# A change to a kernel

A Trainium2 kernel in raw Bass. Each change is traced through the code before it is run; then its result is given, and at the end why.

## The inputs

From the reference program:

~~~python
kernel_name = 'mk_conv_attn_hybrid_d4_conv_nhwc384_r4_58aba1'
~~~

The reference program's inputs, by name, type and shape:

~~~text
x: float32 [8, 16, 16, 96]
L0_conv_w1: float32 [16, 9, 8, 12, 12, 2]
L0_conv_b1: float32 [16, 9, 8, 12, 2]
L0_conv_norm1_w: float32 [96]
L0_conv_norm1_b: float32 [96]
L0_conv_norm2_w: float32 [96]
L0_conv_norm2_b: float32 [96]
L0_conv_mlp_w1: float32 [96, 384]
L0_conv_mlp_b1: float32 [384]
L0_conv_mlp_w2: float32 [384, 96]
L0_conv_mlp_b2: float32 [96]
L1_conv_n1_g: float32 [96]
L1_conv_n1_b: float32 [96]
L1_conv_w_in: float32 [96, 192]
L1_conv_b_in: float32 [192]
L1_conv_k_conv: float32 [3, 3, 1, 192]
L1_conv_on_g: float32 [192]
L1_conv_on_b: float32 [192]
L1_conv_w_out: float32 [192, 96]
L1_conv_b_out: float32 [96]
L1_conv_n2_g: float32 [96]
L1_conv_n2_b: float32 [96]
L1_conv_w1: float32 [96, 384]
L1_conv_b1: float32 [384]
L1_conv_w2: float32 [384, 96]
L1_conv_b2: float32 [96]
L2_attn_w_attn: float32 [96, 288]
L2_attn_w_proj: float32 [96, 96]
L2_ffn_W1: float32 [384, 96]
L2_ffn_b1: float32 [384]
L2_ffn_W2: float32 [96, 384]
L2_ffn_b2: float32 [96]
L3_attn_W_qkv: float32 [96, 288]
L3_attn_W_proj: float32 [96, 96]
L3_attn_b_proj: float32 [96]
L3_ffn_gate_w: float32 [96, 4]
L3_ffn_gate_b: float32 [4]
L3_ffn_w1: float32 [4, 96, 384]
L3_ffn_b1: float32 [4, 384]
L3_ffn_w2: float32 [4, 384, 96]
L3_ffn_b2: float32 [4, 96]
~~~

## The kernel

This version passes the check below. Parts that the changes do not touch are left out, as marked.

~~~python
from contextlib import ExitStack
import numpy as np
import concourse.bass as bass
from concourse import mybir
F32 = mybir.dt.float32
F32R = mybir.dt.float32r
I32 = mybir.dt.int32
BF16 = mybir.dt.bfloat16
ALU = mybir.AluOpType
ACT = mybir.ActivationFunctionType
AX = mybir.AxisListType
B, HH, WW, C = 8, 16, 16, 96
P = 128
TOK = HH * WW
HALVES = TOK // P
# ... lines 16 to 18 left out
CN = IMGS * TOK
# ... lines 20 to 26 left out
GR = GB * BS
# ... lines 28 to 36 left out
KT = 2
KP = len(KEPT) // KT
# ... lines 39 to 44 left out
IMG = PW * (HH + 1)
LEAD = PW + 1
TAPS = [(dy, dx) for dy in (-1, 0, 1) for dx in (-1, 0, 1)]
PE_TAPS = 4
NH, HD = 6, 16
# ... lines 50 to 55 stand in the diff
QG = 5
G1, G2 = HID // QG, C // QG
QB, QEPS = 128.0, 1e-5
QIMGS = QG * (B // QG)
NE = 4
LN_EPS = 1e-5
# ... lines 62 to 68 stand in the diff
        out[name] = (at, at + w)
        at += w
    return out, at
def chunks_of(l):
# ... lines 73 to 75 left out
CONV_DVE = [("update", L0B, 0), ("moments", L1A, 0), ("scale", L1A, 0), ("update", L0B, 1),
            ("moments", L1A, 1), ("scale", L1A, 1), ("update", L0B, 2), ("moments", L1A, 2),
            ("scale", L1A, 2), ("update", L0B, 3), ("moments", L1A, 3), ("scale", L1A, 3),
# ... lines 79 to 83 left out
            ("moments", L1M, 0), ("scale", L1M, 0), ("taps", "m3", 4), ("taps", "m3", 5),
            ("taps", "m3", 6), ("taps", "m3", 7), ("taps", "m3", 8), ("moments", L1M, 1),
            ("taps", "s1", 4), ("taps", "s1", 5), ("scale", L1M, 1), ("update", L1A, 0),
            ("taps", "s1", 6), ("taps", "s1", 7), ("taps", "s1", 8), ("moments", L1B, 0),
            ("update", L1A, 1), ("moments", L1B, 1), ("scale", L1B, 0), ("moments", L1M, 2),
            ("scale", L1B, 1), ("scale", L1M, 2), ("moments", L1M, 3), ("scale", L1M, 3),
            ("update", L1A, 2), ("moments", L1B, 2), ("update", L1A, 3), ("moments", L1B, 3),
            ("scale", L1B, 2), ("scale", L1B, 3), ("update", L1B, 0), ("moments", A2, 0),
            ("scale", A2, 0), ("update", L1B, 1), ("moments", A2, 1), ("scale", A2, 1),
            ("update", L1B, 2), ("moments", A2, 2), ("scale", A2, 2), ("update", L1B, 3),
            ("moments", A2, 3), ("scale", A2, 3)]
CONV_PE = [("turn", L0B, 1), ("up", 0, 0), ("turn", L0B, 2), ("up", 0, 1), ("down", 0, 0),
# ... lines 96 to 99 left out
           ("mix", 0), ("taps", "m3"), ("mix", 1), ("turn_m", 0), ("taps", "s1"), ("loc", "m3"),
           ("loc", "m2"), ("wout", 0), ("turn_m", 1), ("wout", 1), ("loc", "s1"), ("mix", 2),
           ("mix", 3), ("turn", L1B, 1), ("turn_m", 2), ("turn", L1B, 0), ("turn_m", 3),
# ... lines 103 to 106 left out
        ("turn", L1B, 2): 10, "scores": 10}
LN_SEQ = [(l, c) for l in (L0A, L0B) for c in range(CHUNKS)]
LN_SEQ += [x[1:] for x in CONV_DVE if x[0] == "moments"]
SLOTS = [(0, 0), (0, 3), (0, 1), (0, 2), (1, 3), (1, 0), (1, 1), (1, 2)]
# ... lines 111 to 117 stand in the diff
            ("clip", 0): (35, 36), "qgelu": 36, "qdown": 42, ("qmax", 1): (42, 42), ("gamma_max", 1): 45,
            ("gamma_spread", 1): 47, ("clip", 1): (47, 47), "norm2": 49, "scale2": 50, "turn2": 52},
         1: {"turn": 27, "qup": 28, ("qmax", 0): (30, 30), ("gamma_max", 0): 33, ("gamma_spread", 0): 34,
            ("clip", 0): (34, 35), "qgelu": 35, "qdown": 38, ("qmax", 1): (38, 38), ("gamma_max", 1): 39,
# ... lines 122 to 126 left out
def side_bank(what, x, s):
# ... lines 128 to 131 left out
    if what == "gamma_max" and s % QSTEPS == 1:
        return 2
    if what == "gamma_spread" and s % QSTEPS == 0:
        return 7
    return 7 if what in ("down", "turn", "gate_scores") else 6
def quad_at(s, r, lag):
    i = s // QSTEPS - lag
    return i if s % QSTEPS == r and 0 <= i < NQ else None
def stream():
    hooks = {}
    def at(step, *what):
        hooks.setdefault(step, []).append(what)
    at(O["own"], "turn", A2, CHUNKS - 1)
    for j, (a, c) in enumerate(SLOTS):
        base = NI * j
# ... lines 147 to 154 stand in the diff
        at(base + O["proj"], "proj", j)
        at(base + O["norm"], "norm", nxt, c)
        at(base + O["scale"], "scale", nxt, c)
        if nxt != F2:
            at(base + O["turn"], "turn", nxt, c)
        if nxt == MO:
            for what in ("gate_scores", "gate_share", "gate_rank", "gate_norm"):
                at(base + O[what], what, c)
        if nxt == F2:
            chain = CHAIN[c]
            at(base + chain["turn"], "turn", F2, c)
            for k in range(HT):
                at(base + chain["qup"], "qup", c, k)
            n_images = dict(chunks_of(F2))[c] // HALVES
            for n in range(2):
                if n:
                    at(base + chain["qgelu"], "qgelu", c)
                    at(base + chain["qdown"], "qdown", c)
                for im in range(n_images):
                    at(base + chain["qmax", n][im], "qmax", n, c, im)
                for what in ("gamma_max", "gamma_spread"):
                    at(base + chain[what, n], what, n, c)
                for im in range(n_images):
                    at(base + chain["clip", n][im], "clip", n, c, im)
            at(base + chain["norm2"], "norm", A3, c)
            at(base + chain["scale2"], "scale", A3, c)
            at(base + chain["turn2"], "turn", A3, c)
    for e in range(NE):
        at(O["split_w"] + e, "split_w", e)
    for i in range(NE * CHUNKS):
        if i % NE == 0:
            at(STEPS + O["eup"] + 2 * i + O["split_x"], "split_x", i // NE)
        at(STEPS + O["eup"] + 2 * i, "eup", i)
        at(STEPS + O["edown"] + 2 * i, "edown", i)
    return [(s, hooks.get(s, [])) for s in range(max(hooks) + 1)]
LN_SEQ += [h[1:] for _, hooks in stream() for h in hooks if h[0] == "norm"]
GAMMA_SEQ = [h[1:] for _, hooks in stream() for h in hooks if h[0] == "gamma_max"]
LN_NO = {k: n + 1 for n, k in enumerate(LN_SEQ)}
GROUP = {"s": (0, 1), "t": (2, 3, 4, 5)}
def plan_banks():
# ... lines 195 to 219 left out
    for w in CONV_PE:
# ... lines 221 to 226 left out
        elif w[0] == "mix":
            for ho in range(HALVES):
                use((6 if w[1] == 3 else 2) + ho, "mix", w[1], ho)
# ... lines 230 to 241 left out
    for what, k in QKV_BANK.items():
        use(k, what, 0)
    for s, hooks in stream():
        for h in range(2):
            i = quad_at(s, 2 * h, 0)
            if i is not None:
                use_group("s", i, h)
# ... lines 249 to 255 stand in the diff
        if i is not None:
            use_group("t", i)
        for what, *x in hooks:
            if what == "qkv":
                for part, k in QKV_BANK.items():
                    use(k, part, *x)
            if what in ("turn", "turn_o", "turn_n", "qup", "gamma_max", "gamma_spread", "qdown", "gate_scores"):
                use(side_bank(what, x, s), what, *x)
            if what == "proj":
# ... lines 265 to 280 left out
def hybrid_kernel(nc, a, out):
    uses = plan_banks()
    ctx = ExitStack()
    with ctx:
        def sb(name, shape, dt=F32):
            return ctx.enter_context(nc.sbuf_tensor(name, shape, dt))
        def sem(name):
            return ctx.enter_context(nc.semaphore(name))
# ... lines 289 to 291 left out
        at_b, wb = spots(CONST_B)
        const_a, const_b = sb("const_a", [P, wa]), sb("const_b", [P, wb])
        ca = lambda n: const_a[:, at_a[n][0]:at_a[n][1]]
        cb = lambda n: const_b[:, at_b[n][0]:at_b[n][1]]
        ident = ca("ident")
        nmask, krow = ca("nmask"), ca("krow")
        dft = ca("dft").rearrange("p (h n) -> p h n", h=HALVES)
        idft = cb("idft").rearrange("p (k t) -> p k t", k=KT)
        mix = cb("mix").rearrange("p (h t) -> p h t", h=HALVES)
        ident_b, mask_b = sb("ident_b", [P, P], BF16), sb("mask_b", [P, P], BF16)
# ... lines 302 to 307 stand in the diff
        mlp_w1 = [sb(f"mlp_w1_{m}", [P, HID]) for m in range(2)]
        mlp_b1 = [sb(f"mlp_b1_{m}", [P, HT]) for m in range(2)]
        mlp_w2 = [sb(f"mlp_w2_{m}", [P, HT, C]) for m in range(2)]
        bias_row = {l: sb(f"bias_row{l}", [P, C]) for l in (L0B, L1B, F2)}
# ... lines 312 to 330 left out
        normed_t = [sb(f"normed_t{i}", [P, B * TOK]) for i in range(2)]
# ... lines 332 to 334 left out
        arena = sb("arena", [P, 24192])
        class Arena:
            def __init__(self):
                self.at = 0
            def __call__(self, shape, rows=P):
                n = int(np.prod(shape))
                assert self.at + n <= 24192, self.at + n
                v = arena[0:rows, self.at:self.at + n]
# ... lines 343 to 363 left out
        q_t, k_t = ar([2, QT_W]), ar([2, QT_W])
        probs_t = ar([2, STRIPS, 384])
        o_raw = ar([2, QT_W])
# ... lines 367 to 373 left out
        ar.at = max(ar.at, conv_end)
# ... lines 375 to 377 left out
        ar.at = max(ar.at, spec_end)
# ... lines 379 to 387 left out
        top_bits = sb("top_bits", [P, CN], I32)
        bank_filled = [sem(f"bank{i}_filled") for i in range(8)]
        bank_drained = [sem(f"bank{i}_drained") for i in range(8)]
        group_filled = {g: sem(f"group_{g}_filled") for g in GROUP}
        group_drained = {g: sem(f"group_{g}_drained") for g in GROUP}
        x_loaded = [sem(f"x_loaded{c}") for c in range(CHUNKS)]
        const_a_loaded, const_b_loaded = sem("const_a_loaded"), sem("const_b_loaded")
        block_w_loaded = [sem(f"block_w{g}_loaded") for g in range(2)]
        n1_loaded = sem("n1_loaded")
        l0_loaded, l1_loaded, l2_loaded, l3_loaded = (sem(f"l{i}_loaded") for i in range(4))
        q_loaded, stored = sem("q_loaded"), sem("stored")
        stats_ready, moments_ready = sem("stats_ready"), sem("moments_ready")
        eps_added = sem("eps_added")
        rstd_ready, normed_ready = sem("rstd_ready"), sem("normed_ready")
        gap_zero, spec_folded = sem("gap_zero"), sem("spec_folded")
        spec_w_zero, spec_w_rows = sem("spec_w0_zero"), sem("spec_w0_rows")
        spec_w_negated = [sem(f"spec_w{g}_negated") for g in range(2)]
        gain_ready, dc_ready = sem("gain_ready"), sem("dc_ready")
        spec_x_dve = sem("spec_x_dve")
        x_plus_xs, bias_added = sem("x_plus_xs"), sem("bias_added")
        idle_ready = sem("idle_ready")
        ones_ready, bf_ready = sem("ones_ready"), sem("bf_ready")
        sign_summed, sign_centred, sign_ready = sem("sign_summed"), sem("sign_centred"), sem("sign_ready")
        diag_ready, pad_zero, conv_step = sem("diag_ready"), sem("pad_zero"), sem("conv_step")
        kcol_loaded, mixed_rows, o_rows = sem("kcol_loaded"), sem("mixed_rows"), sem("o_rows")
        v_zero, v_pad_ready = sem("v_zero"), sem("v_pad_ready")
        w_heads_zero, w_heads_ready = sem("w_heads_zero"), sem("w_heads_ready")
# ... lines 415 to 420 stand in the diff
        x_split, w_split = sem("x_split"), sem("w_split")
        gate_step, gate_exp_ready = sem("gate_step"), sem("gate_exp_ready")
        def pe_bank(pe, *key):
            k, n, after = uses[key]
# ... lines 425 to 436 left out
        def group_landed(eng, *key):
            g, n, _ = uses[key]
            eng.wait_ge(group_drained[g], n + 1)
        def read_bank(eng, *key):
            k, n, _ = uses[key]
            eng.wait_ge(bank_filled[k], n + 1)
            return bank[k], bank_drained[k]
        def wait_normed(eng, l, c):
            eng.wait_ge(normed_ready, LN_NO[l, c])
        def landed(eng, *key):
            k, n, _ = uses[key]
            eng.wait_ge(bank_drained[k], n + 1)
        tok = lambda t, n=P: slice(P * t, P * t + n)
# ... lines 450 to 473 left out
        def spec_copies(g, b):
            rows = slice(0, 64 + GR)
            return (spec_x[rows, g, :, :, b].rearrange("p q n -> p n q"), bank[b][rows, POS * g:POS * g + POS],
                    block_gain[rows, g, :])
        def spec_pair(g, n, b, images=IMGS):
            rows = slice(0, 64 + GR)
# ... lines 480 to 498 left out
        def _(sp):
# ... lines 500 to 543 left out
            sp.dma_start(e_b2[:, :, :].rearrange("p e c -> p (e c)"),
                         a["L3_ffn_b2"].rearrange("(o e) c -> o (e c)", o=1).broadcast_to([P, NE * C])).then_inc(l3_loaded, 16)
# ... lines 546 to 550 left out
        def _(pe):
# ... lines 552 to 557 left out
            def keep_warm(n, *key):
                ps, _ = pe_bank(pe, *key)
# ... lines 560 to 716 left out
            def qkv(what, j):
# ... lines 718 to 728 left out
                elif what == "qkb":
                    for k in range(2):
                        for im in range(IMGS):
                            mm = nc.tensor.matmul(ps[64 * im:64 * im + 64, TOK * k:TOK * k + TOK],
                                                  w_heads[:, a, k, 4:6, :].rearrange("p h d -> p (h d)"),
                                                  normed_t[l % 2][:, ctok(c, TOK * im + TOK)][:, TOK * im:],
# ... lines 735 to 740 left out
            for what in QKV_BANK:
                qkv(what, 0)
            for s, hooks in stream():
                for h in range(2):
                    i = quad_at(s, 2 * h, 0)
                    if i is None:
                        continue
                    j, col0, heads = quad_of(i)
                    if s == 0:
                        warm = pe_group(pe, "s", 0, 0)[0]
                        for _ in range(WARM["scores"]):
# ... lines 752 to 756 left out
                    banks = pe_group(pe, "s", i, h)
                    for q0, n in ((0, P), (P, TOK)):
                        for e in range(2):
                            rows = slice(64 * h + 32 * e, 64 * h + 32 * e + 32)
                            nc.tensor.matmul(banks[e][:, q0:q0 + n], q_t[rows, j % 2, col0 + q0:col0 + q0 + P],
                                             k_t[rows, j % 2, col0:col0 + n], start=not q0, stop=False)
                    for e in range(2):
                        nc.tensor.matmul(banks[e][:, tok(0)], ident_b[:, :], mask_b[:, :], start=False, stop=False)
                        mm = nc.tensor.matmul(banks[e][:, tok(2)], ident_b[:, :], mask_b[:, :], start=False, stop=True)
                    mm.then_inc(group_filled["s"], 1)
                i = quad_at(s, 1, 1)
                if i is not None:
                    group_landed(pe, "s", i, 1)
                    ps, filled = pe_bank(pe, "nmax_t", i)
# ... lines 771 to 782 stand in the diff
                            mm = nc.tensor.matmul(ps[32 * r:32 * r + 32, P * k:TOK],
                                                  v_sb[:, CT * SLOTS[j][1] + HALVES * im + k, h, :],
                                                  probs_t[:, i % 2, r, TOK * k:TOK + P * k], start=(k == 0), stop=(k == 1))
                    mm.then_inc(filled, 1)
                i = quad_at(s, 3, 1)
                if i is not None:
                    j, col0, heads = quad_of(i)
                    landed(pe, "nmax_t", i)
                    banks = pe_group(pe, "t", i)
# ... lines 792 to 803 stand in the diff
                        for part in QKV_BANK:
                            qkv(part, *x)
                    if what == "turn_o":
                        j, g = x
                        for n in ((2,) if g else (0, 1)):
                            landed(pe, "o", QUADS * j + n)
                        ps, filled = pe_bank(pe, what, j, g)
                        for t in range(2 if g else CT):
                            half, im = divmod(t, IMGS)
                            at = CT + t if g else HALVES * im + half
                            mm = nc.tensor.transpose(ps[:, tok(t)], o_raw[:, j % 2, tok(at)], ident)
                        mm.then_inc(filled, 1)
                    if what == "turn_n":
                        j, = x
                        for g in range(2):
                            landed(pe, "turn_o", j, g)
                        ps, filled = pe_bank(pe, what, j)
                        for t in range(CT):
                            im, half = divmod(t, HALVES)
                            mm = nc.tensor.transpose(ps[0:C, tok(t)], o_norm[:, j % 2, IMGS * half + im, :], ident)
                        mm.then_inc(filled, 1)
                    if what == "proj":
                        j, = x
                        landed(pe, "turn_n", j)
                        pe.wait_ge(o_rows, 2)
                        ps, filled = pe_bank(pe, "down", j)
                        for t in range(CT):
                            mm = nc.tensor.matmul(ps[:, C * t:C * t + C], o_t[:, j % 2, tok(t)],
# ... lines 832 to 853 left out
                    if what == "gamma_spread":
                        k, _ = gamma_no(*x)
# ... lines 856 to 901 left out
        def _(act):
            def turned(l, c, width=CT):
                ps, drained = read_bank(act, "turn", l, c)
                dst = normed_t[l % 2][0:C, ctok(c, P * width)]
                if l in affine:
                    g, b = affine[l]
                    nc.scalar.activation(dst, ps[0:C, 0:P * width], ACT.Identity, bias=b[:, :],
                                         scale=g[:, :]).then_inc(drained, 1)
                else:
                    nc.scalar.activation(dst, ps[0:C, 0:P * width], ACT.Copy).then_inc(drained, 1)
# ... lines 912 to 914 left out
            for v in pad:
                nc.scalar.activation(v, idle_w[:, 0:1].broadcast_to([P, v.shape[-1]]), ACT.Copy).then_inc(pad_zero, 1)
            act.wait_ge(const_a_loaded, 16)
            act.wait_ge(gain_ready, 2)
            for b in SPEC_ACT:
# ... lines 920 to 925 left out
                for im in range(IMGS):
                    _, drained = read_bank(act, "dft", b + im)
                    dst, src, gain = spec_pair(1, GB - 1, b + im, 1)
                    nc.scalar.activation(dst, src, ACT.Identity, scale=gain).then_inc(drained, 1)
            act.wait_ge(block_w_loaded[0], 16)
            dst, src = spec_w_copy(0)
            nc.scalar.activation(dst, src, ACT.Copy, scale=-1.0).then_inc(spec_w_negated[0], 1)
            def spec_back(k):
                ps, drained = read_bank(act, "spec_t", k, 0)
                nc.scalar.activation(spec_ot[:, k, 0:OH, :].rearrange("p o m -> p (o m)"),
                                     ps[0:KROWS, 0:64 * OH], ACT.Copy).then_inc(drained, 1)
            for n in range(0, SBANKS, 2):
                if n == SBANKS - 1:
                    spec_back(0)
                ps, drained = read_bank(act, "spec", n)
# ... lines 941 to 947 left out
            for j, h in ((0, 0), (1, 0), (1, 1), (2, 0), (2, 1)):
                ps, drained = read_bank(act, "inv", 2 * j + h)
                nc.scalar.activation(inv_out(h, j), inv_bank(ps, j), ACT.Copy).then_inc(drained, 1)
            act.wait_ge(l0_loaded, 16 * L0_DMAS)
            turned(L0B, 0)
            for what, *args in CONV_PE:
                x = args[0] if args else None
                if what == "up":
                    m, c = args
                    for k in range(HT):
                        ps, drained = read_bank(act, "up", m, c, k)
# ... lines 959 to 964 left out
                elif what == "win":
# ... lines 966 to 968 left out
                    ps, drained = read_bank(act, "win", x, 0)
# ... lines 970 to 974 left out
                    ps, drained = read_bank(act, "win", x, 1)
# ... lines 976 to 979 left out
                elif what == "loc":
                    ps, drained = read_bank(act, "loc", x)
                    n = int(x[1])
                    for im in range(IMGS):
                        if x[0] == "m":
                            src = ps[:, tok(HALVES * im, HALVES * P)].rearrange("p (h c) -> p h c", h=HALVES)
                            last = nc.scalar.activation(loc[:, :, IMGS * n + im, 0:P], src, ACT.Copy)
                        else:
                            src = ps[:, tok(HALVES * im, HALVES * P)].rearrange("p (h k c) -> p h k c",
                                                                               h=HALVES, k=2)
                            b = 2 * IMGS * n + im
                            last = nc.scalar.activation(loc[:, :, b:b + IMGS + 1:IMGS, P:INNER], src, ACT.Copy)
                    last.then_inc(drained, 1)
                elif what == "turn_m":
                    for k in range(2):
                        ps, drained = read_bank(act, "turn_m", x, k)
                        nc.scalar.activation(mixed_t[k][0:C, ctok(x)], ps[0:C, :], ACT.Identity,
                                             bias=on_b[:, k:k + 1], scale=on_g[:, k:k + 1]).then_inc(drained, 1)
            def qkv(j):
                a, c = SLOTS[j]
                ps, drained = read_bank(act, "qa", j)
                nc.scalar.activation(q_t[:, j % 2, 0:CN], ps[:, :], ACT.Copy).then_inc(drained, 1)
                ps, drained = read_bank(act, "ka", j)
                nc.scalar.activation(k_t[:, j % 2, 0:CN], ps[:, :], ACT.Identity, bias=krow).then_inc(drained, 1)
                ps, drained = read_bank(act, "qkb", j)
                nc.scalar.activation(q_t[:, j % 2, CN:QT_W], ps[:, 0:TOK], ACT.Copy)
                nc.scalar.activation(k_t[:, j % 2, CN:QT_W], ps[:, TOK:CN], ACT.Identity, bias=krow).then_inc(drained, 1)
                ps, drained = read_bank(act, "v", j)
                if j == 0:
                    act.wait_ge(v_pad_ready, 1)
                nc.scalar.activation(v_sb[:, CT * c:CT * c + CT].rearrange("p t h d -> p (t h) d")[:, :, 0:HD],
# ... lines 1011 to 1016 stand in the diff
                    nc.scalar.activation(probs_t[:, i % 2], psum[:, 2:2 + STRIPS, 0:384], ACT.Exp
                                         ).then_inc(group_drained["t"], 1)
# ... lines 1019 to 1029 stand in the diff
                        nc.scalar.activation(o_t[0:C, j % 2, :], ps[0:C, :], ACT.Copy).then_inc(drained, 1)
                    if what == "turn":
                        l, c = x
                        turned(l, c, dict(chunks_of(l))[c])
                    if what == "qup":
                        c, k = x
                        n = TOK * len(images(c))
                        ps, drained = read_bank(act, what, c, k)
                        nc.scalar.activation(qy1[:, k, 0:n], ps[:, 0:n], ACT.Identity,
                                             bias=qb1[:, k:k + 1]).then_inc(drained, 1)
                    if what == "qgelu":
                        for im, b in enumerate(images(*x)):
                            act.wait_ge(qclip, b + 1)
                            nc.scalar.activation(qh[:, :, tok(HALVES * im, TOK)], qy1[:, :, tok(HALVES * im, TOK)],
                                                 ACT.Gelu, scale=qscale[:, 0, 0, b:b + 1]).then_inc(qh_ready, 1)
# ... lines 1045 to 1049 left out
                    if what == "eup":
                        i, = x
                        for k in range(HT):
                            ps, drained = read_bank(act, what, i, k)
# ... lines 1054 to 1056 left out
        def _(dve):
# ... lines 1058 to 1081 left out
            def norm(l, c, src):
# ... lines 1083 to 1088 left out
            def update(l, c):
                ps, drained = read_bank(dve, "down", l, c)
# ... lines 1091 to 1106 left out
            def mean_signs():
                ps, drained = read_bank(dve, "sign_means")
                nc.vector.tensor_scalar(qmean[:, 0, :], ps[:, 0:QG], 1.0 / (G1 * C), None, ALU.mult)
                nc.vector.tensor_scalar(qmean[:, 1, :], ps[:, QG:2 * QG], 1.0 / (G2 * HID), None,
                                        ALU.mult).then_inc(drained, 1)
# ... lines 1112 to 1122 left out
            for c in range(CHUNKS):
# ... lines 1124 to 1127 left out
                if c == 1:
# ... lines 1129 to 1131 left out
                    nc.vector.tensor_tensor(block_gain[:, :, :], nmask.unsqueeze(1).broadcast_to(every),
                                            n1[:, 0].unsqueeze(2).broadcast_to(every), ALU.mult).then_inc(gain_ready, 1)
# ... lines 1134 to 1138 left out
            for b in SPEC_DVE:
                ps, drained = read_bank(dve, "dft", b)
# ... lines 1141 to 1150 left out
            nc.vector.tensor_scalar(v, v, -1.0, None, ALU.mult).then_inc(spec_w_negated[1], 1)
# ... lines 1152 to 1156 left out
            def spec_back(k):
                ps, drained = read_bank(dve, "spec_t", k, 1)
                nc.vector.tensor_copy(spec_ot[:, k, OH:BS, :].rearrange("p o m -> p (o m)"),
                                      ps[0:KROWS, 0:64 * OH]).then_inc(drained, 1)
            for n in range(1, SBANKS, 2):
                ps, drained = read_bank(dve, "spec", n)
# ... lines 1163 to 1170 left out
            ps, drained = read_bank(dve, "inv", 1)
# ... lines 1172 to 1180 left out
            def conv_tap(u, n):
                k, first = int(u[0] == "s"), IMGS * int(u[1])
                dy, dx = TAPS[n]
                for im in range(IMGS):
                    dst = conv[k][:, first + im, :].rearrange("p (y x) -> p y x", x=WW)
                    src = window(k, first + im, dy, dx)
                    if n == PE_TAPS:
                        ps, drained = read_bank(dve, "taps", u, im)
                        nc.vector.scalar_tensor_tensor(dst, src, kcol[k][:, n:n + 1],
                                                       ps[:, 0:TOK].rearrange("p (y x) -> p y x", x=WW),
                                                       ALU.mult, ALU.add).then_inc(drained, 1)
# ... lines 1192 to 1196 left out
                    nc.vector.scalar_tensor_tensor(dst, src, kcol[k][:, n:n + 1], dst,
                                                   ALU.mult, ALU.add).then_inc(conv_step, 1)
            def mixed_tile(c):
                banks = [bank[uses["mix", c, ho][0]] for ho in range(HALVES)]
                return lambda t: banks[t % HALVES][:, INNER * (t // HALVES):INNER * (t // HALVES) + INNER]
            for what, *x in CONV_DVE:
# ... lines 1203 to 1214 left out
                if what == "scale":
                    l, c = x
                    scaled(l, c, mixed_tile(c) if l == L1M else x_tile(c))
                    if l == L1M:
                        dve.wait_ge(normed_ready, LN_NO[L1M, c])
                        for ho in range(HALVES):
                            dve.sem_inc(bank_drained[uses["mix", c, ho][0]], 1)
# ... lines 1222 to 1227 left out
            def split(hi, lo, v, done, n):
# ... lines 1229 to 1235 left out
                nc.vector.tensor_scalar(top, v.bitcast(I32), -4096, None, ALU.bitwise_and).then_inc(done, 1)
# ... lines 1237 to 1239 left out
            def gate_scores(c):
                sc, g1 = score[:, CT * c:CT * c + CT, :], gate1[:, CT * c:CT * c + CT]
                ps, drained = read_bank(dve, "gate_scores", c)
# ... lines 1243 to 1259 left out
            def gate_rank(c):
                sc, g1, gt, ge, gr, spread = gate_views(c)
                pairs = lambda v: v.rearrange("p t (i j) -> p t i j", i=NE)
                rank = lambda k: cb("rank")[:, NE * NE * k:NE * NE * (k + 1)].unsqueeze(1).broadcast_to(
# ... lines 1264 to 1282 left out
            for s, hooks in stream():
# ... lines 1284 to 1293 left out
                if i is not None:
                    j, col0, _ = quad_of(i)
                    ps, drained = read_bank(dve, "nmax_t", i)
                    v = q_t[:, j % 2, col0:col0 + TOK]
                    nc.vector.tensor_tensor(v, ps[:, 0:TOK], v, ALU.add).then_inc(drained, 1)
                for what, *x in hooks:
                    if what == "turn_o":
                        j, g = x
                        ps, drained = read_bank(dve, what, j, g)
# ... lines 1303 to 1311 left out
                    if what == "proj":
                        j, = x
                        a, c = SLOTS[j]
                        ps, drained = read_bank(dve, "down", j)
# ... lines 1316 to 1325 left out
                    if what == "qmax":
# ... lines 1327 to 1330 left out
                        elif im == 0:
                            w = HALVES * len(images(c))
                            ps, drained = read_bank(dve, "qdown", c)
# ... lines 1334 to 1342 left out
                    if what == "gamma_max":
                        k, _ = gamma_no(*x)
                        w = len(images(x[1]))
                        ps, drained = read_bank(dve, what, *x)
# ... lines 1347 to 1352 left out
                        nc.vector.tensor_scalar(qdiag[0:w, k, IMGS:IMGS + w], ident[0:w, 0:w], qmax1[0:w, k:k + 1], CLIP / QB,
                                                ALU.mult, ALU.mult).then_inc(qchain, 1)
                        dve.wait_ge(qchain, 4 * k + 3)
                        nc.vector.tensor_scalar(qdiag[0:w, k, 0:w], ident[0:w, 0:w], qrec[0:w, k:k + 1], QB,
                                                ALU.mult, ALU.mult).then_inc(qchain, 1)
                    if what == "gamma_spread":
                        n, c = x
                        w = len(images(c))
                        ps, drained = read_bank(dve, what, n, c)
                        scales = qscale[:, n, :, IMGS * c:IMGS * c + w]
                        nc.vector.tensor_copy(scales[:, 0:2], ps[:, 0:2 * w].rearrange("p (k b) -> p k b", k=2))
                        nc.vector.tensor_scalar(scales[:, 2], ps[:, w:2 * w], -1.0, None, ALU.mult).then_inc(drained, 1)
                        landed(dve, what, n, c)
                    if what == "clip":
                        n, c, im = x
                        b = images(c)[im]
                        scale, top, low = (qscale[:, n, k, b:b + 1] for k in range(3))
# ... lines 1370 to 1372 left out
                        else:
# ... lines 1374 to 1376 left out
                            nc.vector.scalar_tensor_tensor(xt, v, scale, xt, ALU.mult, ALU.add).then_inc(qclip2, 1)
# ... lines 1378 to 1397 left out
                    if what == "edown":
# ... lines 1399 to 1407 left out
                        ps, drained = read_bank(dve, what, i)
# ... lines 1409 to 1417 left out
        def _(pool):
# ... lines 1419 to 1439 left out
            def head_columns():
# ... lines 1441 to 1444 left out
                for i in range(2):
                    for k, scale in enumerate((HD ** -0.5, 1.0)):
                        nc.gpsimd.tensor_scalar(w_heads[0:C, i, k, :, 0:HD],
                                                w_qkv[i][0:C, C * k:C * k + C].rearrange("p (h d) -> p h d", d=HD),
                                                scale, None, ALU.mult).then_inc(w_heads_ready, 1)
# ... lines 1450 to 1465 left out
            nc.gpsimd.memset(gap[0:1, 0:TILES:HALVES, :, 0:GB], float(TOK) ** 0.5).then_inc(gap_zero, 1)
# ... lines 1467 to 1488 left out
            pool.wait_ge(spec_folded, 3)
            for v in PADDED[len(normed_t):]:
                nc.gpsimd.memset(v[C:P], 0.0).then_inc(pad_rows, 1)
            pool.wait_ge(pad_rows, len(PADDED))
            pool.wait_ge(const_b_loaded, 16)
            nc.gpsimd.tensor_copy(ident_b[:, :], ident).then_inc(bf_ready, 1)
            nc.gpsimd.tensor_copy(mask_b[:, :], cb("mask")).then_inc(bf_ready, 1)
            pool.wait_ge(l0_loaded, 16 * L0_DMAS)
            for c in range(CHUNKS):
                add_bias(L0B, c)
            for n in range(SBANKS):
                landed(pool, "spec", n)
            pool.wait_ge(kcol_loaded, 16)
            for k in range(2):
                for n in range(PE_TAPS):
                    nc.gpsimd.tensor_scalar(tap_diag[:, k, n, :], ident, kcol[k][:, n:n + 1], None,
                                            ALU.mult).then_inc(diag_ready, 1)
# ... lines 1506 to 1514 left out
            landed(pool, "down", L1A, CHUNKS - 1)
            pool.wait_ge(rstd_ready, LN_NO[A2, CHUNKS - 1])
            nc.gpsimd.memset(o_t[C:P], 0.0).then_inc(o_rows, 1)
            pool.wait_ge(o_rows, 1)
# ... lines 1519 to 1525 stand in the diff
                        bias_after(*x)
                    if what == "gate_norm":
                        c, = x
                        t, no = slice(CT * c, CT * c + CT), MOE_CHUNKS.index(c)
                        pool.wait_ge(gate_step, GATE_STEPS * (no + 1))
                        for e in range(NE):
# ... lines 1532 to 1534 left out
                            nc.gpsimd.tensor_tensor(dst, e_b2[:, e, :].unsqueeze(1).broadcast_to([P, CT, C]),
                                                    gates[:, t, e:e + 1].broadcast_to([P, CT, C]),
                                                    ALU.mult).then_inc(bias_sum_step, 1)
# ... lines 1538 to 1541 left out
def constants():
    f = np.float64
    at_a, wa = spots(CONST_A)
    at_b, wb = spots(CONST_B)
    ca, cb = np.zeros((P, wa), f), np.zeros((P, wb), f)
    y, x = np.divmod(np.arange(TOK), WW)
    kh, kw = np.array(FREQS).T
    angle = 2 * np.pi * (np.outer(y, kh) / HH + np.outer(x, kw) / WW)
    norm = float(TOK) ** -0.5
    dft = np.concatenate([np.cos(angle), -np.sin(angle)], 1) * norm
    twice = np.where((kw == 0) | (kw == WW // 2), 1.0, 2.0)
    idft = np.stack([np.cos(angle) * twice * norm, -np.sin(angle) * twice * norm], 2)
    back = idft[:, NF:].copy()
    for n in range(0, NF, HH // 2):
        back[:, n, 1] = idft[:, n, 0]
    back = back.reshape(TOK, 2 * KP * KT).T
    near = lambda d: 0.25 * 0.4 * 0.6 ** np.abs(d) * np.where(d == 0, 2.0, 1.0)
    dy, dx = y[:, None] - y[None, :], x[:, None] - x[None, :]
    mixer = np.eye(TOK) + near(dx) * (dy == 0) + near(dy) * (dx == 0)
    cut = lambda m, at, n: m[:, at[n][0]:at[n][1]]
    cut(ca, at_a, "ident")[:] = np.eye(P)
    for g in range(2):
        for n in range(GB):
            cut(ca, at_a, "nmask")[64 * g + BS * n:64 * g + BS * n + BS, n] = 1
    for n in range(GB):
        cut(ca, at_a, "nmask")[GR + n, n] = 1
    cut(ca, at_a, "krow")[HD::32] = 1
# ... lines 1569 to 1574 stand in the diff
    cut(cb, at_b, "mix")[:] = mixer.reshape(HALVES, P, TOK).transpose(1, 0, 2).reshape(P, -1)
    return {"const_a": ca.astype(np.float32), "const_b": cb.astype(np.float32)}
def laid_out(inputs):
    a = dict(inputs)
    kh, kw = np.array(FREQS).T
    w = np.asarray(a.pop("L0_conv_w1"))[kh, kw].transpose(1, 2, 0, 3, 4).reshape(2, GR, POS * BINS)
    b = np.asarray(a.pop("L0_conv_b1"))[kh, kw].transpose(1, 0, 2, 3).reshape(2, GB, POS * BINS)
    a["spec_w0"] = np.concatenate([w[0], b[0]]).reshape(GR + GB, POS, BINS)
    turned = w[1].reshape(GR, POS, BS, 2)[..., ::-1].reshape(GR, POS * BINS)
    a["spec_w1"] = np.concatenate([w[1], b[1], np.zeros((64 - GR - GB, POS * BINS), w.dtype), turned]
                                  ).reshape(64 + GR, POS, BINS)
    a["qw1_t"] = np.asarray(a.pop("L2_ffn_W1")).T
    a["qw2_t"] = np.asarray(a.pop("L2_ffn_W2")).T.reshape(HT, P, C).transpose(1, 0, 2)
    n1 = np.zeros((P, 2, 2), np.float32)
    for k, name in enumerate(("L0_conv_norm1_w", "L0_conv_norm1_b")):
        v = np.asarray(a.pop(name)).reshape(2, GR).T
# ... lines 1591 to 1594 left out
    w, b = np.asarray(a.pop("L1_conv_w_out")), np.asarray(a.pop("L1_conv_b_out"))
    a["w_out"] = np.zeros((P, 2, C), np.float32)
    a["w_out"][0:C] = w.reshape(2, C, C).transpose(1, 0, 2)
    a["w_out"][C, 1] = b
    a["w_proj"] = np.zeros((P, 2, C), np.float32)
    for i, name in enumerate(("L2_attn_w_proj", "L3_attn_W_proj")):
        a["w_proj"][0:C, i] = np.asarray(a.pop(name))
    a["w_proj"][C, 1] = np.asarray(a.pop("L3_attn_b_proj"))
    k_conv = np.asarray(a.pop("L1_conv_k_conv")).reshape(9, INNER).T
    a["kcol"] = np.stack([k_conv[0:P], np.concatenate([k_conv[P:], k_conv[P:]])], 1)
    a["x"] = np.asarray(a["x"]).reshape(TILES, P, C).transpose(1, 0, 2)
# ... lines 1606 to 1619 left out
~~~

## The check

Each version is built for the chip and then run in the instruction-level simulator with its race detector on. The run must end, and the outputs must be finite and agree with the reference within bounds. A version can fail by a data race, a semaphore race, a deadlock, NaN or inf, wrong values, a read of memory that it has not written, or a refusal by the build. The simulator fills memory that was never written with NaN and refuses most reads of bytes that still belong to an earlier tile.

## Change 1, to the kernel above

~~~diff
--- before.py
+++ after.py
@@ -50,6 +50,7 @@
 STRIPS = 4
 QUADS = 3
 QSTEPS = 4
+VALUE_AT, VALUE_LAG = 3, 2
 NI = QUADS * QSTEPS
 QT_W = 3 * TOK
 NEG = -1e30
@@ -62,7 +63,7 @@
 L0A, L0B, L1A, L1M, L1B, A2, F2, A3, MO = range(9)
 MLP_NORM = (L0B, L1B)
 CONST_A = {"ident": 128, "nmask": 4, "krow": 1, "dft": HALVES * 2 * POS}
-CONST_B = {"mask": 128, "rank": 32, "idft": KT * TOK, "mix": HALVES * TOK}
+CONST_B = {"mask": P, "keep": P, "rank": 32, "idft": KT * TOK, "mix": HALVES * TOK}
 def spots(widths):
     at, out = 0, {}
     for name, w in widths.items():
@@ -111,7 +112,7 @@
 STEPS = NI * len(SLOTS)
 NQ = QUADS * len(SLOTS)
 MOE_CHUNKS = [c for a, c in SLOTS if a == 1]
-O = {"own": 1, "qkv": -4, ("turn_o", 0): 15, ("turn_o", 1): 19, "turn_n": 20, "proj": 23, "norm": 23, "scale": 25,
+O = {"own": 1, "qkv": -4, ("turn_o", 0): 16, ("turn_o", 1): 20, "turn_n": 21, "proj": 24, "norm": 24, "scale": 25,
      "turn": 27, "gate_scores": 31, "gate_share": 32, "gate_rank": 32, "gate_norm": 32, "split_w": 50, "split_x": -4,
      "eup": 1, "edown": 4}
 CHAIN = {0: {"turn": 27, "qup": 28, ("qmax", 0): (29, 30), ("gamma_max", 0): 33, ("gamma_spread", 0): 35,
@@ -147,8 +148,6 @@
         nxt = MO if a else F2 if c in dict(chunks_of(F2)) else A3
         if j:
             at(base + O["qkv"], "qkv", j)
-        for g in range(QUADS):
-            at(base + QSTEPS * (g + 2) + 2, "evac_o", j, g)
         for g in range(2):
             at(base + O["turn_o", g], "turn_o", j, g)
         at(base + O["turn_n"], "turn_n", j)
@@ -249,7 +248,7 @@
         i = quad_at(s, 1, 1)
         if i is not None:
             use(6, "nmax_t", i)
-        i = quad_at(s, 1, 2)
+        i = quad_at(s, VALUE_AT, VALUE_LAG)
         if i is not None:
             use(7, "o", i)
         i = quad_at(s, 3, 1)
@@ -302,6 +301,7 @@
         ones = sb("ones", [P, P])
         idle_act = sb("idle_act", [P, 1])
         idle_w = sb("idle_w", [P, 256], BF16)
+        keep = cb("keep").bitcast(I32)
         n1 = sb("n1", [P, 2, 2])
         block_gain, block_dc = sb("block_gain", [P, 2, GB]), sb("block_dc", [P, 2, GB])
         affine = {l: (sb(f"g{l}", [C, 1]), sb(f"b{l}", [C, 1])) for l in (L0B, L1A, L1B)}
@@ -415,6 +415,7 @@
         o_rec_ready = sem("o_rec_ready")
         bias_sum_step, bias_sum_added = sem("bias_sum_step"), sem("bias_sum_added")
         nmax_zero, pad_rows = sem("nmax_zero"), sem("pad_rows")
+        probs_masked = sem("probs_masked")
         PADDED = (*normed_t, *mlp_w1, w_in, sign1, *w_qkv, gate_w, e_w1)
         qmax_ready, qchain, qclip, qh_ready, qclip2 = (sem("qmax_ready"), sem("qchain"), sem("qclip"),
                                                        sem("qh_ready"), sem("qclip2"))
@@ -771,12 +772,12 @@
                     for t in range(HALVES):
                         mm = nc.tensor.transpose(ps[:, tok(t)], nmax[:, i % 2, t, :], ident)
                     mm.then_inc(filled, 1)
-                i = quad_at(s, 1, 2)
+                i = quad_at(s, VALUE_AT, VALUE_LAG)
                 if i is not None:
                     j, _, heads = quad_of(i)
                     if i % QUADS == 0:
                         landed(pe, "v", j)
-                    group_landed(pe, "t", i)
+                    pe.wait_ge(probs_masked, i + 1)
                     ps, filled = pe_bank(pe, "o", i)
                     for k in range(2):
                         for r, (im, h) in enumerate(heads):
@@ -792,12 +793,9 @@
                     for k0, n in ((0, TOK), (P, P)):
                         for r in range(STRIPS):
                             rows = slice(32 * r, 32 * r + 32)
-                            nc.tensor.matmul(banks[r][:, TOK * (k0 > 0):TOK * (k0 > 0) + n],
+                            mm = nc.tensor.matmul(banks[r][:, TOK * (k0 > 0):TOK * (k0 > 0) + n],
                                              k_t[rows, j % 2, col0 + k0:col0 + k0 + P],
-                                             q_t[rows, j % 2, col0 + k0:col0 + TOK], start=not k0, stop=False)
-                    for r in range(STRIPS):
-                        nc.tensor.matmul(banks[r][:, tok(0)], mask_b[:, :], ident_b[:, :], start=False, stop=False)
-                        mm = nc.tensor.matmul(banks[r][:, tok(2)], mask_b[:, :], ident_b[:, :], start=False, stop=True)
+                                             q_t[rows, j % 2, col0 + k0:col0 + TOK], start=not k0, stop=k0 > 0)
                     mm.then_inc(group_filled["t"], 1)
                 for what, *x in hooks:
                     if what == "qkv":
@@ -1011,6 +1009,12 @@
                                      ps[:, 0:CT * C].rearrange("p (n d) -> p n d", d=HD), ACT.Copy).then_inc(drained, 1)
             qkv(0)
             for s, hooks in stream():
+                i = quad_at(s, VALUE_AT, VALUE_LAG)
+                if i is not None:
+                    j, g = divmod(i, QUADS)
+                    ps, drained = read_bank(act, "o", i)
+                    nc.scalar.activation(o_raw[:, j % 2, TOK * g:TOK * g + TOK], ps[:, 0:TOK], ACT.Copy
+                                         ).then_inc(drained, 1)
                 i = quad_at(s, 3, 1)
                 if i is not None:
                     act.wait_ge(group_filled["t"], uses["t", i][1] + 1)
@@ -1019,11 +1023,6 @@
                 for what, *x in hooks:
                     if what == "qkv":
                         qkv(*x)
-                    if what == "evac_o":
-                        j, g = x
-                        ps, drained = read_bank(act, "o", QUADS * j + g)
-                        nc.scalar.activation(o_raw[:, j % 2, TOK * g:TOK * g + TOK], ps[:, 0:TOK], ACT.Copy
-                                             ).then_inc(drained, 1)
                     if what == "turn_n":
                         j, = x
                         ps, drained = read_bank(act, what, j)
@@ -1519,7 +1518,13 @@
             nc.gpsimd.memset(o_t[C:C + 1], 1.0).then_inc(o_rows, 1)
             pool.wait_ge(o_rows, 2)
             pool.wait_ge(l3_loaded, 16 * L3_DMAS)
-            for _, hooks in stream():
+            for s, hooks in stream():
+                i = quad_at(s, 3, 1)
+                if i is not None:
+                    group_landed(pool, "t", i)
+                    v = probs_t[:, i % 2].rearrange("p r (b q) -> p r b q", q=P)[:, :, 0:3:2, :].bitcast(I32)
+                    nc.gpsimd.tensor_tensor(v, v, keep.unsqueeze(1).unsqueeze(1).broadcast_to([P, STRIPS, 2, P]),
+                                            ALU.mult).then_inc(probs_masked, 1)
                 for what, *x in hooks:
                     if what == "norm":
                         rstd_of(*x)
@@ -1569,6 +1574,7 @@
     cut(ca, at_a, "dft")[:] = dft.reshape(HALVES, P, 2 * POS).transpose(1, 0, 2).reshape(P, -1)
     above = np.where(np.arange(P)[None, :] > np.arange(P)[:, None], NEG, 0.0)
     cut(cb, at_b, "mask")[:] = above
+    keep = np.where(above.T < 0, 0, 1).astype(np.int32)
     i, j = np.divmod(np.arange(NE * NE), NE)
     cut(cb, at_b, "rank")[:] = np.concatenate([j < i, j > i])[None, :]
     cut(cb, at_b, "idft")[0:KROWS] = back.reshape(KT, KROWS, TOK).transpose(1, 0, 2).reshape(KROWS, -1)
~~~

### Trace

1. The diff, hunk by hunk.
   - Constants: `VALUE_AT, VALUE_LAG = 3, 2`.
   - `CONST_B` gains `"keep": P`, and const_b grows by 128 columns (512 bytes per partition).
   - `O`: turn_o goes to 16/20, turn_n to 21, proj and norm to 24.
   - `stream()`: the `evac_o` hooks are removed.
   - `plan_banks`: "o" in bank 7 is used at step residue 3, lag 2.
   - New view `keep = cb("keep").bitcast(I32)`.
   - New semaphore `probs_masked`.
   - PE value block: it moves to residue 3, and its wait becomes `probs_masked >= i + 1`.
   - PE "t" scores: the mask matmuls are dropped, and the second key block carries the stop and the increment.
   - ACT: the evacuation of "o" moves to the head of the step.
   - Pool: it multiplies two blocks of `probs_t` by `keep`.
   - `constants()`: a local named `keep` is computed.

2. Step numbers. `quad_at(s, 3, 1)` gives exp for quad i at s = 4i+7, and `quad_at(s, 3, 2)` gives value and evacuation at s = 4i+11. For quads 0, 1, 2: exp at 7, 11, 15 and value at 11, 15, 19. `turn_o` for j=0 is at 16 and needs "o" 0 and 1 (steps 11, 15). The second is at 20 and needs "o" 2 (step 19). turn_n is at 21 and proj at 24. For j=1, base 12, value steps are 23, 27, 31 and turn_o is at 28 and 32. For j=7, base 84, quad 23 has value at 103 and turn_o 1 at 104. The new offsets keep every consumer after its producer in the unrolled order.

3. Can the value block deadlock? PE at s=11 waits `probs_masked >= 1`. Pool reaches that mask at s=7, after `group_landed(pool, "t", 0)`, which ACT raises by exp 0 at s=7. That needs PE's "t" scores 0 at s=7, which precede the wait. ACT at s=11 waits for "o" 0, which PE issues at s=11 before scores 1. Pool at step 24 may wait in `rstd_of` for DVE, which follows proj at PE step 24. PE's value 3 at step 23 needs mask 3 from Pool step 19, earlier. No printed edge points to a later step.

4. Bank 7 order. The plan visits "o", then "t", then the hooks, and PE visits them in that order. At s=27, "o" 4 is used before the "turn" hook in both. ACT reads "o" before its turn hook at that step, so the sequences agree. Nmax_t and turn_n share step 21 and bank 6, and in both places nmax_t comes first.

5. Is `probs_t[:, i % 2]` overwritten early? Exp 2 (slot 0) is at s=15 on ACT. ACT has by then waited in `read_bank(act, "o", 0)` at s=11. That fill follows the value matmuls, which followed `probs_masked >= 1`. So exp 2 is ordered after Pool's read-modify-write of quad 0 and after PE's reads. The last case, exp 23 after "o" 21, closes in the same way.

6. Is `probs_masked` sound? Only Pool increments it, once per quad, and PE waits for exact counts 1 to 24. The dropped wait on group "t" is implied, since Pool waits for `group_drained["t"]` before it increments. `o_raw[:, j % 2]` is rewritten by ACT two slots later (quad 6, s=35), after turn_o 0 at 16/20 and its consumer turn_n, which ACT passes at 21. That ordering holds through the turn_n read.

7. The accumulation flags in "t". For each strip's bank the matmul with k0=0 starts and the one with k0=128 has `start=False`, `stop=True`, with columns 256:384. The start matmul clears the bits over the whole 2 KiB bank on its quadrants, as the PSUM page of the Trainium skill states. The second therefore overwrites clear columns. `mm` after the loops is the matmul of the last strip, and matmuls complete in program order, so the increment covers all four banks.

8. The Pool operand. `probs_t[:, i%2]` is [128, 4, 384]; split as 3 blocks of 128 and taken `0:3:2` it is [128, 4, 2, 128]. `keep` broadcasts to the same shape, and both lie in SBUF, so Pool may access them. If this integer multiplication goes through fp32, a factor of 1 costs at most the low bits beyond 24, a relative error near 1e-5, which is small. With 0 the result is the bit pattern 0. Whether the builder accepts this integer multiply cannot be settled from the pages; nothing printed forbids it.

9. Who writes the bytes of `cb("keep")` before Pool reads them? On chip, const_b comes by DMA, and Pool has waited `pool.wait_ge(const_b_loaded, 16)`. On the host, `constants()` begins with `cb = np.zeros((P, wb), f)`. The lines that fill it are `cut(cb, at_b, "mask")[:] = above`, the "rank" line, the "idft" line and the "mix" line, then the `return`. The added line is `keep = np.where(above.T < 0, 0, 1).astype(np.int32)`.
   Does any line place this array in `cb`? The hunk header `-1569,6 +1574,7` allows exactly one added line, and the remaining lines up to the return are printed. None cuts "keep". The local dies unused, and the 128 columns stay 0.0, whose bits are integer 0. A line left out cannot name "keep" either, as it is unchanged from a version without that entry.

10. Consequence. Pool multiplies blocks 0 and 2 of every strip by 0, so both diagonal blocks vanish completely. In the value matmul, k=0 feeds output columns 0:256 from probs columns 0:256, and k=1 feeds output columns 128:256 from probs columns 256:384. Queries 0 to 127 draw only on block 0, which is all zero. Queries 128 to 255 keep block 1 alone.
    So for queries 0 to 127 every row of "o" is zero, including whichever row carries the sum of the probabilities.

11. What does normalization do with that zero? The DVE lines in "turn_o" are left out. Names such as `o_rec_ready`, `v_pad_ready` and `o_norm` indicate a padded column of V giving the denominator, and its reciprocal. A reciprocal of 0 is inf, and 0 times inf is NaN. If some guard exists in the left-out lines, the result is finite but the attention of half the tokens is zero, which is wrong values.

12. SBUF growth is 512 bytes per partition; the total cannot be formed from the printed lines.

13. Weighing. Synchronization, banks and accumulation close. The certain fault on every schedule is the unfilled "keep" columns, which zero all diagonal probabilities and leave a zero denominator for the first 128 queries of each image. The forecast is inf or NaN through the reciprocal, with wrong values as the second reading and a refusal of the integer multiply a remote third.

Verdict before the run: it produces NaN or inf (chance of passing: 3 in 100).

### Result

The version produced NaN or inf.

~~~text
NonfiniteError: arena has 16384 nonfinite elements, 50%
~~~

## Trying a fix

Step 9 found the fault: nothing fills `cut(cb, at_b, "keep")`. As in step 11, normalization likely fails: 4 tiles × 4 strips × `HD` make 256 columns, 32768 elements, and the two tiles of queries 0 to 127 make 16384, the message's 50%.

~~~diff
--- before.py
+++ after.py
@@ -1575,5 +1575,5 @@
     above = np.where(np.arange(P)[None, :] > np.arange(P)[:, None], NEG, 0.0)
     cut(cb, at_b, "mask")[:] = above
-    keep = np.where(above.T < 0, 0, 1).astype(np.int32)
+    cut(cb, at_b, "keep")[:] = np.where(above.T < 0, 0, 1).astype(np.int32).view(np.float32)
     i, j = np.divmod(np.arange(NE * NE), NE)
     cut(cb, at_b, "rank")[:] = np.concatenate([j < i, j > i])[None, :]
~~~

The view carries integer 1 as a float32 subnormal, exact in float64 and after the final `astype`, so `keep` reads integers 1 and 0. Allowed keys survive and every query's sum contains its own key. Risks are flushing of subnormals on the host, rounding of the probability's bit pattern if the multiply goes through fp32, and a later ordering fault that the NaN hid. No count or space changes. Passing is likely. Chance of passing: 85 in 100.

The patched version passed the check.

The run confirms that filling the "keep" columns in `constants()` cures the fault, and that the check accepts integer 1 carried as a subnormal float32 through the I32 `bitcast`; the patched version was not run on a chip. It gives up no overlap and no part of the change. The operand behind the 32768 elements rests on left-out lines, which the try marks as likely, and the run does not identify it.

## Why change 1 failed

The deciding rule comes from the code: columns of `cb` that no `cut` line fills keep the value of `np.zeros((P, wb), f)`. Before the change no factor array was needed. The `mask_b` matmuls added `NEG` to the forbidden scores of "t" before the exponential, and the allowed ones kept their values.

A chip would be harmed too, since the zeros arrive by DMA and the diagonal attention is lost there as well (not run).

The trace in hindsight. The forecast was right. Step 9 decided it, by listing the lines that fill `cb` and finding none for "keep"; step 10 carried the zeros to queries 0 to 127.

Step 11 rested on left-out lines and on names such as `o_rec_ready`; the result supports its zero denominator and settles its doubt about a guard: none kept the values finite. Step 8 left open whether the builder takes the integer multiply. The failing version was built and ran, and the patched version passes with that multiply unchanged, so the doubt closes for the builder. No second fault showed.

To carry over. When a change adds an entry to a zero-initialised packed constant, find the host line that writes into that slice, and check that the stored bits suit the view: a float 1.0 read through an I32 bitcast is not integer 1.
